# A change to a kernel

A Trainium2 kernel in Tile. Each change is traced through the code before it is run; then its result is given, and at the end why.

## The kernel

This version passes the check below.

~~~python
import math
from contextlib import ExitStack
import numpy as np
import concourse.bass as bass
import concourse.tile as tile
from concourse import mybir
from concourse.masks import make_identity
from concourse._compat import with_exitstack
F32 = mybir.dt.float32
AF = mybir.ActivationFunctionType
ALU = mybir.AluOpType
AX = mybir.AxisListType
PSUM = bass.MemoryType.PSUM
P = 128
EPS = 1e-5
NUM_HEADS = 16
HEAD_DIM = 32
N_GROUP = 4
TOPK_GROUP = 2
TOP_K = 2
def rope_table(seq_len, dim):
    pos = np.arange(seq_len, dtype=np.float32)[:, None]
    div = np.exp(np.arange(0, dim, 2, dtype=np.float32) * np.float32(-math.log(10000.0) / dim))
    angle = (pos * div.astype(np.float32)).astype(np.float64)
    pe = np.zeros((seq_len, dim), dtype=np.float32)
    pe[:, 0::2] = np.sin(angle)
    pe[:, 1::2] = np.cos(angle)
    return np.ascontiguousarray(pe.T)
@with_exitstack
def sandwich_kernel(
    ctx: ExitStack,
    tc: tile.TileContext,
    x: bass.AP,
    w_dkv: bass.AP,
    b_dkv: bass.AP,
    w_dq: bass.AP,
    b_dq: bass.AP,
    w_uk: bass.AP,
    b_uk: bass.AP,
    w_uv: bass.AP,
    b_uv: bass.AP,
    w_uq: bass.AP,
    b_uq: bass.AP,
    w_kr: bass.AP,
    b_kr: bass.AP,
    w_qr: bass.AP,
    b_qr: bass.AP,
    w_o: bass.AP,
    b_o: bass.AP,
    w_router_t: bass.AP,
    e_bias: bass.AP,
    w_up: bass.AP,
    w_down: bass.AP,
    shared_up: bass.AP,
    shared_down: bass.AP,
    pe_t: bass.AP,
    out: bass.AP,
):
    nc = tc.nc
    B, S, D = x.shape
    NE, _, INTER = w_up.shape
    NSH = shared_up.shape[1] // INTER
    NT = S // P
    NK = D // P
    NI = INTER // P
    NPAIR = NUM_HEADS // 2
    PASS = 4
    NTT = PASS * NT
    SCALE = 1.0 / math.sqrt(HEAD_DIM)
    GSZ = NE // N_GROUP
    const = ctx.enter_context(tc.tile_pool(name="const", bufs=1))
    xpool = ctx.enter_context(tc.tile_pool(name="x", bufs=PASS + 1))
    wpool = ctx.enter_context(tc.tile_pool(name="expert", bufs=2))
    small = ctx.enter_context(tc.tile_pool(name="small", bufs=4))
    def load_x(b):
        t = xpool.tile([P, NT, D], F32, tag="x", name=f"x_{b}")
        for i in range(NT):
            nc.sync.dma_start(t[:, i, :], x[b, i * P : (i + 1) * P, :])
        return t
    xs = {0: load_x(0)}
    ident = const.tile([P, P], F32, name="ident")
    make_identity(nc, ident)
    eps_t = const.tile([P, 1], F32, name="eps_t")
    nc.vector.memset(eps_t, EPS)
    def chunked(src, name):
        t = const.tile([P, src.shape[0] // P, src.shape[1]], F32, name=name)
        nc.sync.dma_start(t, src.rearrange("(c p) n -> p c n", p=P))
        return t
    def column(src, name):
        t = const.tile([P, 1], F32, name=name)
        nc.sync.dma_start(t, src.rearrange("(p o) -> p o", o=1))
        return t
    def on_all_partitions(src, name):
        n = src.shape[0]
        t = const.tile([P, n], F32, name=name)
        nc.sync.dma_start(t, src.partition_broadcast(P))
        return t
    def content_weights(w, b, name):
        wt = const.tile([P, NPAIR, 4, HEAD_DIM], F32, name=f"w_{name}")
        nc.vector.memset(wt, 0.0)
        bt = const.tile([P, NPAIR], F32, name=f"b_{name}")
        nc.vector.memset(bt, 0.0)
        wv = w.rearrange("l (p j d) -> l p j d", j=2, d=HEAD_DIM)
        bv = b.rearrange("(p j d) -> j d p", j=2, d=HEAD_DIM)
        for j in range(2):
            nc.sync.dma_start(wt[:, :, 2 * j, :], wv[:, :, j, :])
            with nc.allow_non_contiguous_dma(reason="a bias of 2 KB, once"):
                nc.sync.dma_start(bt[2 * j * HEAD_DIM : (2 * j + 1) * HEAD_DIM, :], bv[j])
        return wt.rearrange("l p s d -> l p (s d)"), bt
    def rope_weights(w, b, name):
        wt = const.tile([P, NK, 4, HEAD_DIM], F32, name=f"w_{name}")
        nc.vector.memset(wt, 0.0)
        bt = const.tile([P, 1], F32, name=f"b_{name}")
        nc.vector.memset(bt, 0.0)
        for s in (1, 3):
            nc.sync.dma_start(wt[:, :, s, :], w.rearrange("(c p) d -> p c d", p=P))
            nc.sync.dma_start(
                bt[s * HEAD_DIM : (s + 1) * HEAD_DIM, :], b.rearrange("(p o) -> p o", o=1)
            )
        return wt.rearrange("l c s d -> l c (s d)"), bt
    wdkv, bdkv = chunked(w_dkv, "wdkv"), column(b_dkv, "bdkv")
    wdq, bdq = chunked(w_dq, "wdq"), column(b_dq, "bdq")
    wkr, bkr = rope_weights(w_kr, b_kr, "kr")
    wqr, bqr = rope_weights(w_qr, b_qr, "qr")
    pe = const.tile([P, S], F32, name="pe")
    nc.vector.memset(pe, 0.0)
    for s in (1, 3):
        nc.sync.dma_start(pe[s * HEAD_DIM : (s + 1) * HEAD_DIM, :], pe_t)
    wuk, buk = content_weights(w_uk, b_uk, "uk")
    wuq, buq = content_weights(w_uq, b_uq, "uq")
    pe_q = const.tile([P, S], F32, name="pe_q")
    nc.vector.tensor_scalar(pe_q, pe, SCALE, None, ALU.mult)
    nc.vector.tensor_scalar(wuq, wuq, SCALE, None, ALU.mult)
    nc.vector.tensor_scalar(buq, buq, SCALE, None, ALU.mult)
    wuv = const.tile([P, D], F32, name="wuv")
    nc.sync.dma_start(wuv, w_uv)
    buv = on_all_partitions(b_uv, "buv")
    wo = chunked(w_o, "wo")
    bo = on_all_partitions(b_o, "bo")
    wr = chunked(w_router_t, "wr")
    ebias = on_all_partitions(e_bias, "ebias")
    tri = const.tile([P, NE, NE], F32, name="tri")
    nc.vector.memset(tri, 0.0)
    for i in range(1, NE):
        nc.vector.memset(tri[:, i, 0:i], 1.0)
    def load_unit(u):
        if u < NSH:
            up = shared_up[:, u * INTER : (u + 1) * INTER]
            down = shared_down[u * INTER : (u + 1) * INTER, :]
        else:
            up, down = w_up[u - NSH], w_down[u - NSH]
        wu = wpool.tile([P, NK, INTER], F32, tag="wu", name=f"wu_{u}")
        wd = wpool.tile([P, NI, D], F32, tag="wd", name=f"wd_{u}")
        nc.sync.dma_start(wu, up.rearrange("(c p) i -> p c i", p=P))
        nc.sync.dma_start(wd, down.rearrange("(c p) d -> p c d", p=P))
        return wu, wd
    def norm_stats(rows, name):
        n = len(rows)
        mv = small.tile([P, n, 2], F32, tag="mv", name=f"mv_{name}")
        for i, r in enumerate(rows):
            st = small.tile([P, 6], F32, tag="st", name=f"st_{name}_{i}")
            nc.vector.bn_stats(st, r)
            nc.vector.bn_aggr(mv[:, i, :], st)
        rstd = small.tile([P, n], F32, tag="rstd", name=f"rstd_{name}")
        nc.scalar.activation(rstd, mv[:, :, 1], AF.Sqrt, bias=eps_t)
        nc.vector.reciprocal(rstd, rstd)
        return mv, rstd
    def normalize(dst, src, mv, rstd, i):
        nc.vector.tensor_scalar(
            dst, src, mv[:, i, 0:1], rstd[:, i : i + 1], ALU.subtract, ALU.mult
        )
    def norm_transposed(xb, pool, psum, dstT, name):
        mv, rstd = norm_stats([xb[:, i, :] for i in range(NT)], name)
        for i in range(NT):
            xn = pool.tile([P, D], F32, tag="xn", name=f"xn_{name}_{i}")
            normalize(xn, xb[:, i, :], mv, rstd, i)
            pt = psum.tile([P, NK, P], F32, tag="t", name=f"pt_{name}_{i}")
            for k in range(NK):
                nc.tensor.transpose(pt[:, k, :], xn[:, k * P : (k + 1) * P], ident)
            nc.scalar.copy(dstT[:, :, i * P : (i + 1) * P], pt)
    def attention(b, pools):
        xb = xs[b]
        sb1, sb2, kqp, pp, cp, ps_s, ps_t, ps_o = pools
        xnT = sb1.tile([P, NK, S], F32, tag="xnT", name=f"xnT_{b}")
        norm_transposed(xb, sb2, ps_t, xnT, f"a{b}")
        def project(w, name):
            ps = ps_o.tile([P, S], F32, tag="o", name=f"ps_{name}_{b}")
            for k in range(NK):
                nc.tensor.matmul(
                    ps, lhsT=w[:, k, :], rhs=xnT[:, k, :], start=(k == 0), stop=(k == NK - 1)
                )
            return ps
        def latent(w, bias, name):
            ps = project(w, name)
            t = sb1.tile([P, S], F32, tag=name, name=f"{name}_{b}")
            nc.scalar.activation(t, ps, AF.Identity, bias=bias)
            return t
        def rope(w, bias, table, name):
            ps = project(w, name)
            t = sb1.tile([P, S], F32, tag=name, name=f"{name}_{b}")
            nc.vector.scalar_tensor_tensor(t, ps, bias, table, ALU.add, ALU.mult)
            return t
        ckv = latent(wdkv, bdkv, "ckv")
        cq = latent(wdq, bdq, "cq")
        kr = rope(wkr, bkr, pe, "kr")
        qr = rope(wqr, bqr, pe_q, "qr")
        v = sb1.tile([P, NT, D], F32, tag="v", name=f"v_{b}")
        for i in range(NT):
            ps = ps_o.tile([P, D], F32, tag="o", name=f"ps_v_{b}_{i}")
            nc.tensor.matmul(ps, lhsT=ckv[:, i * P : (i + 1) * P], rhs=wuv, start=True, stop=True)
            nc.vector.tensor_tensor(v[:, i, :], ps, buv, ALU.add)
        kq = {}
        def pair(p):
            got = []
            for w, bias, c, r, tag in ((wuk, buk, ckv, kr, "k"), (wuq, buq, cq, qr, "q")):
                ps = ps_o.tile([P, S], F32, tag="o", name=f"ps_{tag}_{b}_{p}")
                nc.tensor.matmul(ps, lhsT=w[:, p, :], rhs=c, start=True, stop=True)
                t = kqp.tile([P, S], F32, tag=tag, name=f"{tag}_{b}_{p}")
                nc.vector.scalar_tensor_tensor(t, ps, bias[:, p : p + 1], r, ALU.add, ALU.add)
                got.append(t)
            kq[p] = got
        def scores(p, q2):
            k, q = kq[p]
            tiles = []
            for qt in (2 * q2, 2 * q2 + 1):
                ps = ps_s.tile([P, 2, S], F32, tag="s", name=f"s_{b}_{p}_{qt}")
                for j in range(2):
                    r0 = j * 64
                    nc.tensor.matmul(
                        ps[:, j, :],
                        lhsT=q[r0 : r0 + 64, qt * P : (qt + 1) * P],
                        rhs=k[r0 : r0 + 64, :],
                        start=True,
                        stop=True,
                    )
                tiles.append(ps)
            return tiles
        def softmax(p, q2, tiles):
            got = []
            for qt, ps in zip((2 * q2, 2 * q2 + 1), tiles):
                nmax = small.tile([P, 2], F32, tag="nmax", name=f"nmax_{b}_{p}_{qt}")
                nc.vector.tensor_reduce(nmax, ps, AX.X, ALU.max, negate=True)
                pr = pp.tile([P, 2, S], F32, tag="p", name=f"p_{b}_{p}_{qt}")
                den = small.tile([P, 2], F32, tag="den", name=f"den_{b}_{p}_{qt}")
                for j in range(2):
                    nc.scalar.activation(
                        pr[:, j, :],
                        ps[:, j, :],
                        AF.Exp,
                        bias=nmax[:, j : j + 1],
                        accum_out=den[:, j : j + 1],
                    )
                rden = small.tile([P, 2], F32, tag="rden", name=f"rden_{b}_{p}_{qt}")
                nc.vector.reciprocal(rden, den)
                for j in range(2):
                    nc.gpsimd.tensor_scalar(
                        pr[:, j, :], pr[:, j, :], rden[:, j : j + 1], 1.0, ALU.mult, ALU.mult
                    )
                got.append(pr)
            return got
        def keys_first(p, q2, got):
            if q2 == 0:
                pTs[p] = cp.tile([P, 2, NT, S], F32, tag="pT", name=f"pT_{b}_{p}")
            for qt, pr in zip((2 * q2, 2 * q2 + 1), got):
                for j in range(2):
                    pt = ps_t.tile([P, NT, P], F32, tag="t", name=f"pt_{b}_{p}_{qt}_{j}")
                    for c in range(NT):
                        nc.tensor.transpose(pt[:, c, :], pr[:, j, c * P : (c + 1) * P], ident)
                    to = pTs[p][:, j, :, qt * P : (qt + 1) * P]
                    if j == 0:
                        nc.vector.tensor_copy(to, pt)
                    else:
                        nc.scalar.copy(to, pt)
        def weighted_sum(p, half):
            if p % 2 == 0 and half == 0:
                contexts.append(ps_o.tile([P, S], F32, tag="o", name=f"o_{b}_{p}"))
            o = contexts[-1]
            for c in (2 * half, 2 * half + 1):
                for j in range(2):
                    h = 2 * p + j
                    r0 = (h % 4) * HEAD_DIM
                    nc.tensor.matmul(
                        o[r0 : r0 + HEAD_DIM, :],
                        lhsT=v[:, c, h * HEAD_DIM : (h + 1) * HEAD_DIM],
                        rhs=pTs[p][:, j, c, :],
                        start=(c == 0),
                        stop=(c == NT - 1),
                    )
            if p % 2 == 1 and half == 1:
                t = cp.tile([P, S], F32, tag="ctx", name=f"ctx_{b}_{p}", bufs=NK + 1)
                nc.scalar.copy(t, o)
                contexts[-1] = t
        pTs, contexts, probs = {}, [], {}
        STEPS = 2 * NPAIR
        pair(0)
        pair(1)
        for g in range(STEPS + 3):
            if g < STEPS:
                tiles = scores(g // 2, g % 2)
                probs[g] = softmax(g // 2, g % 2, tiles)
            if g % 2 == 1 and 4 <= g + 1 < STEPS:
                pair((g + 1) // 2)
            if 0 <= g - 3 < STEPS:
                weighted_sum((g - 3) // 2, (g - 3) % 2)
            if 0 <= g - 1 < STEPS:
                keys_first((g - 1) // 2, (g - 1) % 2, probs.pop(g - 1))
        ao = sb1.tile([P, NT, D], F32, tag="ao", name=f"ao_{b}")
        for i in range(NT):
            ps = ps_o.tile([P, D], F32, tag="o", name=f"ps_ao_{b}_{i}")
            for c in range(NK):
                nc.tensor.matmul(
                    ps,
                    lhsT=contexts[c][:, i * P : (i + 1) * P],
                    rhs=wo[:, c, :],
                    start=(c == 0),
                    stop=(c == NK - 1),
                )
            nc.vector.tensor_tensor(ao[:, i, :], ps, bo, ALU.add)
        add_norm(xb, [ao[:, i, :] for i in range(NT)], f"o{b}")
    def add_norm(xb, rows, name):
        mv, rstd = norm_stats(rows, name)
        for i, r in enumerate(rows):
            normalize(r, r, mv, rstd, i)
            nc.gpsimd.tensor_tensor(xb[:, i, :], xb[:, i, :], r, ALU.add)
    def top(values, n, k, per, rp, name):
        shape = [P, per, n, n]
        other = values.unsqueeze(2).to_broadcast(shape)
        this = values.unsqueeze(3).to_broadcast(shape)
        gt = rp.tile(shape, F32, tag=f"gt{n}", name=f"gt_{name}")
        nc.vector.tensor_tensor(gt, other, this, ALU.is_gt)
        eq = rp.tile(shape, F32, tag=f"eq{n}", name=f"eq_{name}")
        nc.vector.tensor_tensor(eq, other, this, ALU.is_equal)
        before = tri[:, 0:n, 0:n].unsqueeze(1).to_broadcast(shape)
        nc.vector.tensor_tensor(eq, eq, before, ALU.mult)
        nc.vector.tensor_tensor(gt, gt, eq, ALU.add)
        chosen = rp.tile([P, per, n], F32, tag=f"chosen{n}", name=f"chosen_{name}")
        nc.vector.tensor_reduce(chosen, gt, AX.X, ALU.add)
        nc.vector.tensor_scalar(chosen, chosen, float(k), None, ALU.is_lt)
        return chosen
    def route(xT, rp, psum, name):
        ps = psum.tile([P, NT, NE], F32, tag="t", name=f"ps_r_{name}")
        for i in range(NT):
            for k in range(NK):
                nc.tensor.matmul(
                    ps[:, i, :],
                    lhsT=xT[:, k, i * P : (i + 1) * P],
                    rhs=wr[:, k, :],
                    start=(k == 0),
                    stop=(k == NK - 1),
                )
        sc = rp.tile([P, NT, NE], F32, tag="sc", name=f"sc_{name}")
        nc.scalar.activation(sc, ps, AF.Sigmoid)
        s = rp.tile([P, NT, NE], F32, tag="s", name=f"s_{name}")
        nc.vector.tensor_tensor(s, sc, ebias.unsqueeze(1).to_broadcast([P, NT, NE]), ALU.add)
        assert GSZ == 4
        sg = s.rearrange("p t (g e) -> p (t g) e", e=GSZ)
        two = rp.tile([P, NT * N_GROUP, 6], F32, tag="two", name=f"two_{name}")
        nc.vector.tensor_tensor(two[:, :, 0:3], sg[:, :, 0:3], sg[:, :, 1:4], ALU.add)
        nc.vector.tensor_tensor(two[:, :, 3:5], sg[:, :, 0:2], sg[:, :, 2:4], ALU.add)
        nc.vector.tensor_tensor(two[:, :, 5:6], sg[:, :, 0:1], sg[:, :, 3:4], ALU.add)
        gs = rp.tile([P, NT, N_GROUP], F32, tag="gs", name=f"gs_{name}")
        nc.vector.tensor_reduce(gs.rearrange("p t g -> p (t g)"), two, AX.X, ALU.max)
        gm = top(gs, N_GROUP, TOPK_GROUP, NT, rp, f"g_{name}")
        gmb = gm.rearrange("p t g -> p (t g)").unsqueeze(2).to_broadcast([P, NT * N_GROUP, GSZ])
        nc.vector.tensor_tensor(sg, sg, gmb, ALU.mult)
        comb = rp.tile([P, NT, NE], F32, tag="comb", name=f"comb_{name}", bufs=PASS)
        nc.vector.tensor_tensor(comb, top(s, NE, TOP_K, NT, rp, f"e_{name}"), sc, ALU.mult)
        total = rp.tile([P, NT], F32, tag="total", name=f"total_{name}")
        nc.vector.tensor_reduce(total, comb, AX.X, ALU.add)
        nc.vector.tensor_scalar(total, total, 1e-20, None, ALU.add)
        nc.vector.reciprocal(total, total)
        nc.vector.tensor_tensor(
            comb, comb, total.unsqueeze(2).to_broadcast([P, NT, NE]), ALU.mult
        )
        return comb
    def ffn(first, units, pools):
        xtp, accp, hp, rp, ps_h, ps_y, ps_t = pools
        xT, comb = [], []
        for g in range(PASS):
            t = xtp.tile([P, NK, S], F32, tag="xT", name=f"xT_{first}_{g}")
            norm_transposed(xs[first + g], hp, ps_t, t, f"f{first + g}")
            xT.append(t)
            comb.append(route(t, rp, ps_t, f"{first + g}"))
        acc = [
            accp.tile([P, NT, D], F32, tag="acc", name=f"acc_{first}_{g}") for g in range(PASS)
        ]
        def hidden(u, g):
            wu = units[u][0]
            hT = hp.tile([P, NI, S], F32, tag="hT", name=f"hT_{first}_{u}_{g}")
            for i in range(NI):
                ps = ps_h.tile([P, S], F32, tag="h", name=f"h_{first}_{u}_{g}_{i}")
                for k in range(NK):
                    nc.tensor.matmul(
                        ps,
                        lhsT=wu[:, k, i * P : (i + 1) * P],
                        rhs=xT[g][:, k, :],
                        start=(k == 0),
                        stop=(k == NK - 1),
                    )
                r = hp.tile([P, S], F32, tag="r", name=f"r_{first}_{u}_{g}_{i}")
                nc.scalar.activation(r, ps, AF.Relu)
                nc.vector.tensor_tensor(hT[:, i, :], r, r, ALU.mult)
            return hT
        def contribute(u, g, hT):
            wd = units[u][1]
            for t in range(NT):
                ps = ps_y.tile([P, D], F32, tag="y", name=f"y_{first}_{u}_{g}_{t}")
                for i in range(NI):
                    nc.tensor.matmul(
                        ps,
                        lhsT=hT[:, i, t * P : (t + 1) * P],
                        rhs=wd[:, i, :],
                        start=(i == 0),
                        stop=(i == NI - 1),
                    )
                a = acc[g][:, t, :]
                if u == 0:
                    nc.vector.tensor_copy(a, ps)
                elif u < NSH:
                    nc.vector.tensor_tensor(a, ps, a, ALU.add)
                else:
                    e = u - NSH
                    nc.vector.scalar_tensor_tensor(
                        a, ps, comb[g][:, t, e : e + 1], a, ALU.mult, ALU.add
                    )
            if u == NSH + NE - 1:
                xb = xs[first + g]
                add_norm(xb, [acc[g][:, t, :] for t in range(NT)], f"y{first + g}")
                for t in range(NT):
                    nc.sync.dma_start(out[first + g, t * P : (t + 1) * P, :], xb[:, t, :])
        waiting = None
        for u in range(NSH + NE):
            for g in range(PASS):
                item = (u, g, hidden(u, g))
                if waiting is not None:
                    contribute(*waiting)
                waiting = item
            if u >= 1 and u + 1 < NSH + NE:
                units[u + 1] = load_unit(u + 1)
        contribute(*waiting)
    for first in range(0, B, PASS):
        units = {}
        with ExitStack() as st:
            def pool(name, bufs, space=None):
                kw = {} if space is None else {"space": space}
                return st.enter_context(tc.tile_pool(name=f"{name}_{first}", bufs=bufs, **kw))
            pools = (
                pool("a_sb1", 1),
                pool("a_sb2", 2),
                pool("a_kq", 3),
                pool("a_p", 4),
                pool("a_c", 2),
                pool("a_ps_s", 2, PSUM),
                pool("a_ps_t", 2, PSUM),
                pool("a_ps_o", 2, PSUM),
            )
            for b in range(first, first + PASS):
                if b not in xs:
                    xs[b] = load_x(b)
                if b + 1 < min(B, first + PASS) and b + 1 not in xs:
                    xs[b + 1] = load_x(b + 1)
                with tc.manual_schedule(engines={mybir.EngineType.PE}):
                    attention(b, pools)
            for u in range(2):
                units[u] = load_unit(u)
        with ExitStack() as st:
            def pool(name, bufs, space=None):
                kw = {} if space is None else {"space": space}
                return st.enter_context(tc.tile_pool(name=f"{name}_{first}", bufs=bufs, **kw))
            pools = (
                pool("f_xT", PASS),
                pool("f_acc", PASS),
                pool("f_h", 2),
                pool("f_r", 2),
                pool("f_ps_h", 3, PSUM),
                pool("f_ps_y", 3, PSUM),
                pool("f_ps_t", 2, PSUM),
            )
            if first + PASS < B:
                xs[first + PASS] = load_x(first + PASS)
            ffn(first, units, pools)
_INS = [
    "L0_attn_x",
    "L0_attn_W_DKV", "L0_attn_b_DKV", "L0_attn_W_DQ", "L0_attn_b_DQ",
    "L0_attn_W_UK", "L0_attn_b_UK", "L0_attn_W_UV", "L0_attn_b_UV",
    "L0_attn_W_UQ", "L0_attn_b_UQ", "L0_attn_W_KR", "L0_attn_b_KR",
    "L0_attn_W_QR", "L0_attn_b_QR", "L0_attn_W_O", "L0_attn_b_O",
    "L0_ffn_router_weight", "L0_ffn_e_bias", "L0_ffn_w_up", "L0_ffn_w_down",
    "L0_ffn_shared_up", "L0_ffn_shared_down",
]
def kernel(**inputs):
    import concourse.bacc as bacc
    from concourse.bass_utils import run_bass_kernel_spmd
    nc = bacc.Bacc("TRN2", target_bir_lowering=False, num_devices=1)
    arrays, args = {}, []
    def give(name, a):
        arrays[name] = np.ascontiguousarray(a)
        args.append(
            nc.dram_tensor(name, a.shape, mybir.dt.from_np(a.dtype), kind="ExternalInput").ap()
        )
    for name in _INS:
        a = np.asarray(inputs[name])
        give(f"in_{name}_dram", a.T if name == "L0_ffn_router_weight" else a)
    shape = tuple(inputs["L0_attn_x"].shape)
    give("pe_dram", rope_table(shape[1], HEAD_DIM))
    args.append(nc.dram_tensor("out_0_dram", shape, F32, kind="ExternalOutput").ap())
    with tile.TileContext(nc) as tc:
        sandwich_kernel(tc, *args)
    r = run_bass_kernel_spmd(nc, [arrays], core_ids=[0])
    return r.results[0]["out_0_dram"]
~~~

## The check

Each version is built for the chip and then run in the instruction-level simulator with its race detector on. The run must end, and the outputs must be finite and agree with the reference within bounds. A version can fail by a data race, a semaphore race, a deadlock, NaN or inf, wrong values, a read of memory that it has not written, or a refusal by the build. The simulator fills memory that was never written with NaN and refuses most reads of bytes that still belong to an earlier tile. Tile gives a tile its slot at its first write; tiles of one tag take their slots in the order in which the code first writes them, while other ready work may be reordered; a deadlock over slots is found when the kernel is built.

## Change 1, to the kernel above

~~~diff
--- before.py
+++ after.py
@@ -64,13 +64,10 @@
     NK = D // P
     NI = INTER // P
     NPAIR = NUM_HEADS // 2
-    PASS = 4
-    NTT = PASS * NT
     SCALE = 1.0 / math.sqrt(HEAD_DIM)
     GSZ = NE // N_GROUP
     const = ctx.enter_context(tc.tile_pool(name="const", bufs=1))
-    xpool = ctx.enter_context(tc.tile_pool(name="x", bufs=PASS + 1))
-    wpool = ctx.enter_context(tc.tile_pool(name="expert", bufs=2))
+    xpool = ctx.enter_context(tc.tile_pool(name="x", bufs=2))
     small = ctx.enter_context(tc.tile_pool(name="small", bufs=4))
     def load_x(b):
         t = xpool.tile([P, NT, D], F32, tag="x", name=f"x_{b}")
@@ -143,17 +140,6 @@
     nc.vector.memset(tri, 0.0)
     for i in range(1, NE):
         nc.vector.memset(tri[:, i, 0:i], 1.0)
-    def load_unit(u):
-        if u < NSH:
-            up = shared_up[:, u * INTER : (u + 1) * INTER]
-            down = shared_down[u * INTER : (u + 1) * INTER, :]
-        else:
-            up, down = w_up[u - NSH], w_down[u - NSH]
-        wu = wpool.tile([P, NK, INTER], F32, tag="wu", name=f"wu_{u}")
-        wd = wpool.tile([P, NI, D], F32, tag="wd", name=f"wd_{u}")
-        nc.sync.dma_start(wu, up.rearrange("(c p) i -> p c i", p=P))
-        nc.sync.dma_start(wd, down.rearrange("(c p) d -> p c d", p=P))
-        return wu, wd
     def norm_stats(rows, name):
         n = len(rows)
         mv = small.tile([P, n, 2], F32, tag="mv", name=f"mv_{name}")
@@ -322,13 +308,14 @@
         for i, r in enumerate(rows):
             normalize(r, r, mv, rstd, i)
             nc.gpsimd.tensor_tensor(xb[:, i, :], xb[:, i, :], r, ALU.add)
-    def top(values, n, k, per, rp, name):
+    def top(values, n, k, per, rp, pp, name):
         shape = [P, per, n, n]
         other = values.unsqueeze(2).to_broadcast(shape)
         this = values.unsqueeze(3).to_broadcast(shape)
-        gt = rp.tile(shape, F32, tag=f"gt{n}", name=f"gt_{name}")
+        mp, tag = (pp, "p") if n == NE else (rp, None)
+        gt = mp.tile(shape, F32, tag=tag or "gt", name=f"gt_{name}")
         nc.vector.tensor_tensor(gt, other, this, ALU.is_gt)
-        eq = rp.tile(shape, F32, tag=f"eq{n}", name=f"eq_{name}")
+        eq = mp.tile(shape, F32, tag=tag or "eq", name=f"eq_{name}")
         nc.vector.tensor_tensor(eq, other, this, ALU.is_equal)
         before = tri[:, 0:n, 0:n].unsqueeze(1).to_broadcast(shape)
         nc.vector.tensor_tensor(eq, eq, before, ALU.mult)
@@ -337,7 +324,7 @@
         nc.vector.tensor_reduce(chosen, gt, AX.X, ALU.add)
         nc.vector.tensor_scalar(chosen, chosen, float(k), None, ALU.is_lt)
         return chosen
-    def route(xT, rp, psum, name):
+    def route(xT, rp, pp, psum, name):
         ps = psum.tile([P, NT, NE], F32, tag="t", name=f"ps_r_{name}")
         for i in range(NT):
             for k in range(NK):
@@ -360,11 +347,12 @@
         nc.vector.tensor_tensor(two[:, :, 5:6], sg[:, :, 0:1], sg[:, :, 3:4], ALU.add)
         gs = rp.tile([P, NT, N_GROUP], F32, tag="gs", name=f"gs_{name}")
         nc.vector.tensor_reduce(gs.rearrange("p t g -> p (t g)"), two, AX.X, ALU.max)
-        gm = top(gs, N_GROUP, TOPK_GROUP, NT, rp, f"g_{name}")
+        gm = top(gs, N_GROUP, TOPK_GROUP, NT, rp, pp, f"g_{name}")
         gmb = gm.rearrange("p t g -> p (t g)").unsqueeze(2).to_broadcast([P, NT * N_GROUP, GSZ])
         nc.vector.tensor_tensor(sg, sg, gmb, ALU.mult)
-        comb = rp.tile([P, NT, NE], F32, tag="comb", name=f"comb_{name}", bufs=PASS)
-        nc.vector.tensor_tensor(comb, top(s, NE, TOP_K, NT, rp, f"e_{name}"), sc, ALU.mult)
+        comb = rp.tile([P, NT, NE], F32, tag="comb", name=f"comb_{name}")
+        chosen = top(s, NE, TOP_K, NT, rp, pp, f"e_{name}")
+        nc.vector.tensor_tensor(comb, chosen, sc, ALU.mult)
         total = rp.tile([P, NT], F32, tag="total", name=f"total_{name}")
         nc.vector.tensor_reduce(total, comb, AX.X, ALU.add)
         nc.vector.tensor_scalar(total, total, 1e-20, None, ALU.add)
@@ -372,113 +360,309 @@
         nc.vector.tensor_tensor(
             comb, comb, total.unsqueeze(2).to_broadcast([P, NT, NE]), ALU.mult
         )
-        return comb
-    def ffn(first, units, pools):
-        xtp, accp, hp, rp, ps_h, ps_y, ps_t = pools
-        xT, comb = [], []
-        for g in range(PASS):
-            t = xtp.tile([P, NK, S], F32, tag="xT", name=f"xT_{first}_{g}")
-            norm_transposed(xs[first + g], hp, ps_t, t, f"f{first + g}")
-            xT.append(t)
-            comb.append(route(t, rp, ps_t, f"{first + g}"))
-        acc = [
-            accp.tile([P, NT, D], F32, tag="acc", name=f"acc_{first}_{g}") for g in range(PASS)
-        ]
-        def hidden(u, g):
-            wu = units[u][0]
-            hT = hp.tile([P, NI, S], F32, tag="hT", name=f"hT_{first}_{u}_{g}")
-            for i in range(NI):
-                ps = ps_h.tile([P, S], F32, tag="h", name=f"h_{first}_{u}_{g}_{i}")
+        return comb, chosen
+    T = B * S
+    REGION = T + P
+    NTILES = (TOP_K * T) // P + NE - 1
+    dram = ctx.enter_context(tc.tile_pool(name="dram", bufs=1, space=bass.MemoryType.DRAM))
+    table = dram.tile([NE * REGION + P, D], F32, name="table")
+    y_rows = dram.tile([NTILES * P, D], F32, name="y_rows")
+    x_rows = dram.tile([T, D], F32, name="x_rows")
+    s_rows = dram.tile([T, D], F32, name="s_rows")
+    keep = ctx.enter_context(tc.tile_pool(name="keep", bufs=1))
+    I32 = mybir.dt.int32
+    slots = [keep.tile([P, NT, TOP_K], I32, name=f"slots_{b}") for b in range(B)]
+    which = keep.tile([P, B * NT, TOP_K, NE], F32, name="which")
+    place = keep.tile([P, B * NT, TOP_K], F32, name="place")
+    weight = keep.tile([P, B * NT, TOP_K], F32, name="weight")
+    counts = [keep.tile([P, NE], F32, name=f"counts_{i}") for i in range(B + 1)]
+    ones = keep.tile([P, P], F32, name="ones")
+    nc.vector.memset(ones, 1.0)
+    nc.vector.memset(counts[0], 0.0)
+    earlier = keep.tile([P, P], F32, name="earlier")
+    nc.gpsimd.memset(earlier, 1.0)
+    nc.gpsimd.affine_select(
+        out=earlier, in_=earlier, pattern=[[1, P]], compare_op=ALU.is_gt, fill=0.0,
+        base=0, channel_multiplier=-1,
+    )
+    eR = keep.tile([P, NE], F32, name="eR")
+    nc.gpsimd.iota(eR, pattern=[[REGION, NE]], base=0, channel_multiplier=0,
+                   allow_small_or_imprecise_dtypes=True)
+    def scatter(dst, idx, src):
+        ins = nc.gpsimd.indirect_dma_start(
+            out=dst,
+            out_offset=bass.IndirectOffsetOnAxis(ap=idx, axis=0),
+            in_=src,
+            in_offset=None,
+        )
+        return ins
+    def assign(b, comb, chosen, xn, rp, psum):
+        cum = rp.tile([P, NT + 1, NE], F32, tag="cum", name=f"cum_{b}")
+        nc.vector.memset(cum[:, 0, :], 0.0)
+        for i in range(NT):
+            nc.vector.tensor_tensor(cum[:, i + 1, :], cum[:, i, :], chosen[:, i, :], ALU.add)
+        ps = psum.tile([P, NT + 1, NE], F32, tag="t", name=f"ps_pos_{b}")
+        nc.tensor.matmul(ps, lhsT=ones, rhs=cum, start=True, stop=False)
+        nc.tensor.matmul(ps[:, 0:NT, :], lhsT=earlier, rhs=chosen, start=False, stop=True)
+        nc.vector.tensor_tensor(counts[b + 1], ps[:, NT, :], counts[b], ALU.add)
+        base = rp.tile([P, NE], F32, tag="base", name=f"base_{b}")
+        nc.vector.tensor_tensor(base, counts[b], eR, ALU.add)
+        slot = rp.tile([P, NT, NE], F32, tag="slot", name=f"slot_{b}")
+        nc.vector.tensor_tensor(
+            slot, ps[:, 0:NT, :], base.unsqueeze(1).to_broadcast([P, NT, NE]), ALU.add
+        )
+        mine = rp.tile([P, NT, NE], F32, tag="mine", name=f"mine_{b}")
+        nc.vector.tensor_tensor(mine, slot, chosen, ALU.mult)
+        pl = place[:, b * NT : (b + 1) * NT, :]
+        total = rp.tile([P, NT], F32, tag="stotal", name=f"stotal_{b}")
+        nc.vector.tensor_reduce(total, mine, AX.X, ALU.add)
+        nc.vector.tensor_reduce(pl[:, :, 1], mine, AX.X, ALU.max)
+        nc.vector.tensor_tensor(pl[:, :, 0], total, pl[:, :, 1], ALU.subtract)
+        nc.vector.tensor_copy(slots[b], pl)
+        for i in range(NT):
+            for j in range(TOP_K):
+                scattered.append(scatter(table[:, :], slots[b][:, i, j : j + 1], xn[:, i, :]))
+        for j in range(TOP_K):
+            wh = which[:, b * NT : (b + 1) * NT, j, :]
+            nc.vector.tensor_tensor(
+                wh, slot, pl[:, :, j].unsqueeze(2).to_broadcast([P, NT, NE]), ALU.is_equal
+            )
+            nc.vector.tensor_tensor(mine, wh, comb, ALU.mult)
+            nc.vector.tensor_reduce(weight[:, b * NT : (b + 1) * NT, j], mine, AX.X, ALU.add)
+    scattered = []
+    def plan(rp):
+        n = counts[B]
+        pads = rp.tile([P, NE], F32, name="pads")
+        nc.vector.tensor_tensor(pads, n, eR, ALU.add)
+        lane = rp.tile([P, 1], F32, name="lane")
+        nc.gpsimd.iota(lane, pattern=[[0, 1]], base=0, channel_multiplier=1,
+                       allow_small_or_imprecise_dtypes=True)
+        zeros = rp.tile([P, D], F32, name="zeros")
+        nc.vector.memset(zeros, 0.0)
+        padi = rp.tile([P, NE], I32, name="padi")
+        nc.vector.tensor_scalar(padi, pads, lane, None, ALU.add)
+        for e in range(NE):
+            scattered.append(scatter(table[:, :], padi[:, e : e + 1], zeros))
+        NQ = T // P
+        steps = rp.tile([P, NTILES + 1], F32, name="steps")
+        nc.gpsimd.iota(steps, pattern=[[1, NTILES + 1]], base=0, channel_multiplier=0,
+                       allow_small_or_imprecise_dtypes=True)
+        full = rp.tile([P, NE], F32, name="full")
+        nc.vector.tensor_scalar(full, n, 1.0 / P, None, ALU.mult)
+        big = rp.tile([P, NE, NQ], F32, name="big_q")
+        nc.vector.tensor_tensor(
+            big,
+            full.unsqueeze(2).to_broadcast([P, NE, NQ]),
+            steps[:, 0:NQ].unsqueeze(1).to_broadcast([P, NE, NQ]),
+            ALU.is_gt,
+        )
+        tiles = rp.tile([P, NE], F32, name="tiles")
+        nc.vector.tensor_reduce(tiles, big, AX.X, ALU.add)
+        ends = rp.tile([P, NE, NE], F32, name="ends")
+        nc.vector.tensor_tensor(
+            ends, tri[:, 0:NE, 0:NE], tiles.unsqueeze(1).to_broadcast([P, NE, NE]), ALU.mult
+        )
+        first = rp.tile([P, NE], F32, name="first")
+        nc.vector.tensor_reduce(first, ends, AX.X, ALU.add)
+        last = rp.tile([P, NE], F32, name="last")
+        nc.vector.tensor_tensor(last, first, tiles, ALU.add)
+        shape = [P, NTILES, NE]
+        at = steps[:, 0:NTILES].unsqueeze(2).to_broadcast(shape)
+        cmp = rp.tile(shape, F32, name="cmp")
+        expert = rp.tile([P, NTILES], F32, name="expert")
+        nc.vector.tensor_tensor(cmp, at, last.unsqueeze(1).to_broadcast(shape), ALU.is_ge)
+        nc.vector.tensor_reduce(expert, cmp, AX.X, ALU.add)
+        begun = rp.tile([P, NTILES], F32, name="begun")
+        nc.vector.tensor_tensor(cmp, at, first.unsqueeze(1).to_broadcast(shape), ALU.is_ge)
+        nc.vector.tensor_tensor(cmp, cmp, first.unsqueeze(1).to_broadcast(shape), ALU.mult)
+        nc.vector.tensor_reduce(begun, cmp, AX.X, ALU.max)
+        row = rp.tile([P, NTILES], F32, name="row")
+        nc.vector.tensor_tensor(row, steps[:, 0:NTILES], begun, ALU.subtract)
+        used = rp.tile([P, NTILES], F32, name="used")
+        nc.vector.tensor_scalar(used, expert, float(NE), float(P), ALU.is_lt, ALU.mult)
+        nc.vector.tensor_tensor(row, row, used, ALU.mult)
+        nc.vector.tensor_scalar(used, expert, float(REGION), None, ALU.mult)
+        lists = rp.tile([P, 2, NTILES], I32, name="lists")
+        nc.vector.tensor_tensor(lists[:, 0, :], row, used, ALU.add)
+        nc.vector.tensor_scalar(lists[:, 1, :], expert, float(NE - 1), None, ALU.min)
+        shift = rp.tile([P, NE], F32, name="shift")
+        nc.vector.scalar_tensor_tensor(shift, first, float(P), eR, ALU.mult, ALU.subtract)
+        shape = [P, B * NT, TOP_K, NE]
+        nc.vector.tensor_tensor(
+            which, which, shift.unsqueeze(1).unsqueeze(1).to_broadcast(shape), ALU.mult
+        )
+        moved = rp.tile([P, B * NT, TOP_K], F32, name="moved")
+        nc.vector.tensor_reduce(moved, which, AX.X, ALU.add)
+        back = keep.tile([P, B * NT, TOP_K], I32, name="back")
+        nc.vector.tensor_tensor(back, moved, place, ALU.add)
+        return lists, back
+    def square(dst, ps, pool, name):
+        r = pool.tile(list(dst.shape), F32, tag="r", name=f"r_{name}")
+        nc.scalar.activation(r, ps, AF.Relu)
+        nc.vector.tensor_tensor(dst, r, r, ALU.mult)
+    def shared(b, xT, hT, finish, hp, psum):
+        NH = NSH * NI
+        for i in range(NH):
+            if i % NI == 0:
+                wsu = hp.tile([P, NK, INTER], F32, tag="wsu", name=f"wsu_{b}_{i}", bufs=2)
+                cols = shared_up[:, i * P : i * P + INTER]
+                nc.sync.dma_start(wsu, cols.rearrange("(c p) i -> p c i", p=P))
+            ps = psum.tile([P, S], F32, tag="o", name=f"h_{b}_{i}")
+            for k in range(NK):
+                nc.tensor.matmul(
+                    ps,
+                    lhsT=wsu[:, k, (i % NI) * P : (i % NI + 1) * P],
+                    rhs=xT[:, k, :],
+                    start=(k == 0),
+                    stop=(k == NK - 1),
+                )
+            square(hT[:, i, :], ps, hp, f"{b}_{i}")
+        for t in range(NT):
+            ps = psum.tile([P, D], F32, tag="o", name=f"y_{b}_{t}")
+            for i in range(NH):
+                nc.tensor.matmul(
+                    ps,
+                    lhsT=hT[:, i, t * P : (t + 1) * P],
+                    rhs=wsd[:, i, :],
+                    start=(i == 0),
+                    stop=(i == NH - 1),
+                )
+            finish(t, ps)
+    def routed(j, row, e, pools):
+        xp, wp, hp, ps_t, ps_h, ps_y = pools
+        xg = xp.tile([P, D], F32, tag="xg", name=f"xg_{j}")
+        nc.sync.dma_start(xg, table[bass.ds(row, P), :])
+        wu = wp.tile([P, NK, INTER], F32, tag="wu", name=f"wu_{j}")
+        wd = wp.tile([P, NI, D], F32, tag="wd", name=f"wd_{j}")
+        nc.sync.dma_start(wu, w_up[bass.ds(e, 1)].rearrange("o (c p) i -> p (o c) i", p=P))
+        nc.sync.dma_start(wd, w_down[bass.ds(e, 1)].rearrange("o (c p) d -> p (o c) d", p=P))
+        pt = ps_t.tile([P, NK, P], F32, tag="t", name=f"pt_g_{j}")
+        for k in range(NK):
+            nc.tensor.transpose(pt[:, k, :], xg[:, k * P : (k + 1) * P], ident)
+        xT = xp.tile([P, NK, P], F32, tag="xT", name=f"xTg_{j}")
+        nc.scalar.copy(xT, pt)
+        ph = ps_h.tile([P, NI, P], F32, tag="h", name=f"hg_{j}")
+        for i in range(NI):
+            for k in range(NK):
+                nc.tensor.matmul(
+                    ph[:, i, :],
+                    lhsT=wu[:, k, i * P : (i + 1) * P],
+                    rhs=xT[:, k, :],
+                    start=(k == 0),
+                    stop=(k == NK - 1),
+                )
+        hT = hp.tile([P, NI, P], F32, tag="hTg", name=f"hTg_{j}")
+        r = hp.tile([P, NI, P], F32, tag="rg", name=f"rg_{j}")
+        nc.scalar.activation(r, ph, AF.Relu)
+        nc.vector.tensor_tensor(hT, r, r, ALU.mult)
+        py = ps_y.tile([P, D], F32, tag="y", name=f"yg_{j}")
+        for i in range(NI):
+            nc.tensor.matmul(
+                py, lhsT=hT[:, i, :], rhs=wd[:, i, :], start=(i == 0), stop=(i == NI - 1)
+            )
+        y = hp.tile([P, D], F32, tag="yg", name=f"ysb_{j}", bufs=3)
+        nc.vector.tensor_copy(y, py)
+        nc.scalar.dma_start(y_rows[j * P : (j + 1) * P, :], y)
+    def combine(b, xb, acc, back, pool):
+        for i in range(NT):
+            c = b * NT + i
+            for j in range(TOP_K):
+                g = pool.tile([P, D], F32, tag="g", name=f"g_{c}_{j}", bufs=4)
+                nc.gpsimd.indirect_dma_start(
+                    out=g,
+                    out_offset=None,
+                    in_=y_rows[:, :],
+                    in_offset=bass.IndirectOffsetOnAxis(ap=back[:, c, j : j + 1], axis=0),
+                )
+                nc.vector.scalar_tensor_tensor(
+                    acc[:, i, :], g, weight[:, c, j : j + 1], acc[:, i, :], ALU.mult, ALU.add
+                )
+        add_norm(xb, [acc[:, i, :] for i in range(NT)], f"y{b}")
+        for i in range(NT):
+            nc.sync.dma_start(out[b, i * P : (i + 1) * P, :], xb[:, i, :])
+    wsd = chunked(shared_down, "wsd")
+    LATE = 1
+    late = {}
+    latep = ctx.enter_context(tc.tile_pool(name="late", bufs=LATE))
+    fh = ctx.enter_context(tc.tile_pool(name="fh", bufs=1))
+    with ExitStack() as st:
+        def pool(name, bufs, space=None):
+            kw = {} if space is None else {"space": space}
+            return st.enter_context(tc.tile_pool(name=name, bufs=bufs, **kw))
+        pools = (
+            pool("a_sb1", 1),
+            pool("a_sb2", 2),
+            pool("a_kq", 2),
+            pool("a_p", 3),
+            pool("a_c", 2),
+            pool("a_ps_s", 2, PSUM),
+            pool("a_ps_t", 2, PSUM),
+            pool("a_ps_o", 2, PSUM),
+        )
+        rp = pool("a_r", 1)
+        for b in range(B):
+            if b not in xs:
+                xs[b] = load_x(b)
+            if b + 1 < B:
+                xs[b + 1] = load_x(b + 1)
+            with tc.manual_schedule(engines={mybir.EngineType.PE}):
+                attention(b, pools)
+            xb = xs.pop(b)
+            for i in range(NT):
+                r0 = b * S + i * P
+                nc.sync.dma_start(x_rows[r0 : r0 + P, :], xb[:, i, :])
+            wait = b >= B - LATE
+            xT = (latep if wait else pools[0]).tile(
+                [P, NK, S], F32, tag="fT" if wait else "xnT", name=f"xT_{b}")
+            xn = pools[0].tile([P, NT, D], F32, tag="ao", name=f"xn_{b}")
+            mv, rstd = norm_stats([xb[:, i, :] for i in range(NT)], f"f{b}")
+            for i in range(NT):
+                normalize(xn[:, i, :], xb[:, i, :], mv, rstd, i)
+                pt = pools[6].tile([P, NK, P], F32, tag="t", name=f"pt_f{b}_{i}")
                 for k in range(NK):
-                    nc.tensor.matmul(
-                        ps,
-                        lhsT=wu[:, k, i * P : (i + 1) * P],
-                        rhs=xT[g][:, k, :],
-                        start=(k == 0),
-                        stop=(k == NK - 1),
-                    )
-                r = hp.tile([P, S], F32, tag="r", name=f"r_{first}_{u}_{g}_{i}")
-                nc.scalar.activation(r, ps, AF.Relu)
-                nc.vector.tensor_tensor(hT[:, i, :], r, r, ALU.mult)
-            return hT
-        def contribute(u, g, hT):
-            wd = units[u][1]
-            for t in range(NT):
-                ps = ps_y.tile([P, D], F32, tag="y", name=f"y_{first}_{u}_{g}_{t}")
-                for i in range(NI):
-                    nc.tensor.matmul(
-                        ps,
-                        lhsT=hT[:, i, t * P : (t + 1) * P],
-                        rhs=wd[:, i, :],
-                        start=(i == 0),
-                        stop=(i == NI - 1),
-                    )
-                a = acc[g][:, t, :]
-                if u == 0:
-                    nc.vector.tensor_copy(a, ps)
-                elif u < NSH:
-                    nc.vector.tensor_tensor(a, ps, a, ALU.add)
-                else:
-                    e = u - NSH
-                    nc.vector.scalar_tensor_tensor(
-                        a, ps, comb[g][:, t, e : e + 1], a, ALU.mult, ALU.add
-                    )
-            if u == NSH + NE - 1:
-                xb = xs[first + g]
-                add_norm(xb, [acc[g][:, t, :] for t in range(NT)], f"y{first + g}")
-                for t in range(NT):
-                    nc.sync.dma_start(out[first + g, t * P : (t + 1) * P, :], xb[:, t, :])
-        waiting = None
-        for u in range(NSH + NE):
-            for g in range(PASS):
-                item = (u, g, hidden(u, g))
-                if waiting is not None:
-                    contribute(*waiting)
-                waiting = item
-            if u >= 1 and u + 1 < NSH + NE:
-                units[u + 1] = load_unit(u + 1)
-        contribute(*waiting)
-    for first in range(0, B, PASS):
-        units = {}
-        with ExitStack() as st:
-            def pool(name, bufs, space=None):
-                kw = {} if space is None else {"space": space}
-                return st.enter_context(tc.tile_pool(name=f"{name}_{first}", bufs=bufs, **kw))
-            pools = (
-                pool("a_sb1", 1),
-                pool("a_sb2", 2),
-                pool("a_kq", 3),
-                pool("a_p", 4),
-                pool("a_c", 2),
-                pool("a_ps_s", 2, PSUM),
-                pool("a_ps_t", 2, PSUM),
-                pool("a_ps_o", 2, PSUM),
-            )
-            for b in range(first, first + PASS):
-                if b not in xs:
-                    xs[b] = load_x(b)
-                if b + 1 < min(B, first + PASS) and b + 1 not in xs:
-                    xs[b + 1] = load_x(b + 1)
-                with tc.manual_schedule(engines={mybir.EngineType.PE}):
-                    attention(b, pools)
-            for u in range(2):
-                units[u] = load_unit(u)
-        with ExitStack() as st:
-            def pool(name, bufs, space=None):
-                kw = {} if space is None else {"space": space}
-                return st.enter_context(tc.tile_pool(name=f"{name}_{first}", bufs=bufs, **kw))
-            pools = (
-                pool("f_xT", PASS),
-                pool("f_acc", PASS),
-                pool("f_h", 2),
-                pool("f_r", 2),
-                pool("f_ps_h", 3, PSUM),
-                pool("f_ps_y", 3, PSUM),
-                pool("f_ps_t", 2, PSUM),
-            )
-            if first + PASS < B:
-                xs[first + PASS] = load_x(first + PASS)
-            ffn(first, units, pools)
+                    nc.tensor.transpose(pt[:, k, :], xn[:, i, k * P : (k + 1) * P], ident)
+                nc.scalar.copy(xT[:, :, i * P : (i + 1) * P], pt)
+            comb, chosen = route(xT, rp, pools[3], pools[6], f"{b}")
+            assign(b, comb, chosen, xn, rp, pools[6])
+            if wait:
+                late[b] = xT
+            else:
+                def finish(t, ps):
+                    y = pools[1].tile([P, D], F32, tag="ysh", name=f"ysh_{b}_{t}")
+                    nc.scalar.copy(y, ps)
+                    nc.sync.dma_start(s_rows[b * S + t * P : b * S + (t + 1) * P, :], y)
+                hT = pools[4].tile([P, NSH * NI, S], F32, tag="pT", name=f"hT_{b}")
+                shared(b, xT, hT, finish, fh, pools[7])
+    with ExitStack() as st:
+        def pool(name, bufs, space=None):
+            kw = {} if space is None else {"space": space}
+            return st.enter_context(tc.tile_pool(name=name, bufs=bufs, **kw))
+        rp = pool("p_r", 1)
+        xp, wp, hp = pool("g_x", 3), pool("g_w", 2), pool("g_h", 2)
+        cp = pool("c", 2)
+        ps_t, ps_h, ps_y = pool("g_ps_t", 2, PSUM), pool("g_ps_h", 2, PSUM), pool("g_ps_y", 2, PSUM)
+        ps_o = pool("g_ps_o", 2, PSUM)
+        lists, back = plan(rp)
+        with tc.manual_schedule(engines={mybir.EngineType.SP}):
+            for j in range(NTILES):
+                row = nc.sync.value_load(lists[0:1, 0, j : j + 1], min_val=0, max_val=NE * REGION)
+                e = nc.sync.value_load(lists[0:1, 1, j : j + 1], min_val=0, max_val=NE - 1)
+                routed(j, row, e, (xp, wp, hp, ps_t, ps_h, ps_y))
+        for b in range(B - LATE, B):
+            acc = cp.tile([P, NT, D], F32, tag="acc", name=f"acc_{b}", bufs=3)
+            hT = cp.tile([P, NSH * NI, S], F32, tag="hT", name=f"hT_{b}", bufs=1)
+            shared(b, late[b], hT, lambda t, ps: nc.scalar.copy(acc[:, t, :], ps), fh, ps_o)
+            late[b] = acc
+        for b in range(B):
+            xb = xpool.tile([P, NT, D], F32, tag="x", name=f"x2_{b}")
+            acc = late[b] if b in late else cp.tile(
+                [P, NT, D], F32, tag="acc", name=f"acc2_{b}", bufs=3)
+            for i in range(NT):
+                r0 = b * S + i * P
+                nc.sync.dma_start(xb[:, i, :], x_rows[r0 : r0 + P, :])
+                if b not in late:
+                    nc.sync.dma_start(acc[:, i, :], s_rows[r0 : r0 + P, :])
+            combine(b, xb, acc, back, cp)
 _INS = [
     "L0_attn_x",
     "L0_attn_W_DKV", "L0_attn_b_DKV", "L0_attn_W_DQ", "L0_attn_b_DQ",
~~~

### Trace

1. The diff, hunk by hunk.
- Constants: `PASS` and `wpool` go; `xpool` gets 2 slots; `load_unit` goes.
- `top`, `route`: the expert `gt`/`eq` move to tag "p" of `a_p`; `chosen` is returned.
- New DRAM tiles `table`, `y_rows`, `x_rows`, `s_rows`; pool `keep`; `earlier`, `eR`.
- `assign`: a new PSUM group in tag "t", slot numbers, indirect scatters into `table`.
- `plan`: zero pads, `lists`, `back`.
- `shared`, `routed` (register-addressed DMAs), `combine` (gathers).
- Main body: `a_kq` 3→2, `a_p` 4→3; tags "xnT", "ao", "pT" reused; second scope with four PSUM pools.

2. Shapes. The input shapes are not printed. `weighted_sum` covers c = 0..3, so NT = 4 and S = 512. `contexts` has 4 entries, so NK = 4 and D = 512. GSZ = 4 gives NE = 16. B, INTER and NSH are unknown. The passing loop makes B a multiple of 4.

3. Does `a_kq` with 2 slots deadlock under the manual PE order? `pair(2)` is written at g = 3, after `scores(1, 1)`. It needs the slot of k_0, last read by `scores(0, 1)` at g = 1. In general `pair(p)` comes at g = 2p−1, and pair p−2 was last read at g = 2p−3. The last, `pair(7)` at g = 13, needs pair 5, last read at g = 11. No cycle forms.

4. Does `a_p` with 3 slots deadlock? Name the tiles A0, A1 (g = 0) and B0, B1 (g = 1).
- g = 0 takes two slots. At g = 1, B0 takes the third and B1 waits for A0.
- A0 is released by the transposes in `keys_first(0, 0)`, which come later at g = 1.
- PE order at g = 1 is `scores`, then those transposes. `scores` needs both "s" slots, freed by the Exp of A0 and A1, which had slots.
- The transposes of A0, j = 0 and 1, use the two "t" slots, both free, so A0 is released without help from ScalarE.
- ScalarE is not in the manual set, so `nc.scalar.copy(to, pt)` is ready work that may pass the blocked Exp of B1. Even in code order, B1's Exp runs once A0 is free.

5. A middle trip, g = 3. PE runs `scores`, `pair(2)`, `weighted_sum(0, 0)`, then the transposes of g = 2's tiles.
- The second Exp of g = 3 waits for the first tile of g = 2, hence for those transposes.
- `pair(2)` takes both "o" slots. `weighted_sum` then needs one back, which VectorE's `scalar_tensor_tensor` frees.
- In code order that instruction follows `reciprocal(rden, den)` of the blocked tile. If VectorE kept code order this would be a cycle. It is not under `manual_schedule`, and the tags "k"/"q" differ from "rden", so the ready instruction may go first.
- At g = 4, the copies of the transposed tiles of g = 3 write `pT_1`, in the second "pT" slot. At g = 5, `pT_2` follows `weighted_sum(1, 0)` in PE order and needs `pT_0`, released at g = 4.
- The cycle depends on reordering and is avoided by it.

6. PSUM space. Scope 1 is unchanged at 4+2+2 banks. `ps_pos` is 5×16×4 = 320 B, inside one bank. Scope 2 has four pools of 2 slots, 8 banks if `ph` (NI×512 B) fits a bank, that is NI ≤ 4. The SBUF total cannot be formed without INTER, NSH and B.

7. The group in `assign`. The first matmul has `start=True` over 80 columns. The second adds onto columns 0..63 with `start=False`. The Trainium skill, "PSUM — Partial Sum Buffer", says a matmul without the first flag adds where the bits are set, and the first matmul set them. `earlier[p, f]` keeps 1 where f − p > 0, so token f counts the chosen tokens on lower partitions. `ones.T @ cum[:, i]` counts earlier tiles, and column NT is the sequence total. Slots are unique per expert.

8. `place`. `mine` has two chosen entries. Max gives the larger and total − max gives the smaller, also when the smaller is 0 (expert 0, first token). The values are small integers, exact in fp32. For `wh`, regions are disjoint because base + position ≤ T < REGION, so only the owning expert matches. `mine` is overwritten only after its reductions.

9. Scatters. Each DMA has 128 distinct rows. Pads cover rows e·REGION + n_e + 0..127, at most e·REGION + T + 127, inside the region and disjoint from token rows. All scatters name `table[:, :]` as the output, and the `xg` load names the same pool tile, so Tile has the read-after-write edge. The list `scattered` is never used, so no ordering comes from it.

10. `plan` for used tiles. `tiles` = ceil(n/128), from n/128 > step over steps 0..NQ−1. `first` is the exclusive prefix through `tri`. `expert` counts the experts with last ≤ j, which skips empty ones. `begun` is the largest first ≤ j; later experts have first ≥ last_e > j. The row is (j − begun)·128 + e·REGION. The last tile of e ends below n_e + 128 and is covered by the pads. `back` = place + first·128 − e·REGION = first·128 + position, the matching row of `y_rows`. These indices agree.

11. Unused tiles: is every j < NTILES backed by written rows? NTILES = 2T/128 + 15 is the upper bound of Σ ceil(n_e/128). The sum reaches it only if total padding is 15×128 = 1920 rows. With about 64 rows of padding per expert the padding is near 1024, so about 7 tiles stay unused.
- For such j, `expert` = 16, `used` = 0 in `is_lt`, so `row` = 0, and then `used = expert * REGION` gives `lists[:, 0, j]` = 16·REGION.
- `table` has `NE * REGION + P` rows, so the read of `table[bass.ds(row, P), :]` is in bounds.

12. Who writes rows NE·REGION .. NE·REGION+127? Token scatters stay below e·REGION + T for e ≤ 15. `for e in range(NE)` writes pads only for e = 0..15, and the highest pad row is 15·REGION + T + 127 = 16·REGION − 1. No other line writes `table`. So `nc.sync.dma_start(xg, table[bass.ds(row, P), :])` reads memory never written, which the simulator holds as NaN.

13. Where the NaN goes. `xg` feeds the transposes, `xT`, `ph`, Relu, `hT`, `py`, and the rows j·128.. of `y_rows`. `back` points only at first·128 + position of real tokens, never at those rows, so `out` would stay finite. The NaN does pass through TensorE, PSUM and ScalarE on the way. The check lists both the unwritten read and NaN on the way as failures. The read comes first. The stated refusal covers bytes of an earlier tile, whereas fresh DRAM is NaN-filled, so the event may surface as NaN. Whether a NaN that never reaches an output stops the run, the Trainium skill does not say.

14. Remaining places.
- `finish` closes over `b` but runs within the same trip.
- "acc" has 3 slots: `acc_{B-1}` holds one until the end, and the others rotate through two.
- `xn` takes the "ao" slot after `add_norm` has read `ao`; `xT_b`, but for the last sequence's, takes "xnT" after the projections.
- `x_rows` and `s_rows` are written before the reload.
- GpSimd touches no PSUM operand.
- `value_load` runs on SP, which issues the three register-addressed DMAs; the register budget for NTILES unrolled trips is not printed.

15. Weighing. The build risks (SBUF, registers, the cycle of step 5) are possible but not shown by the printed lines. The read in step 12 happens on every schedule for any ordinary routing. It may be harmless, since the results are discarded, but the bytes are unwritten and the values that then travel through the engines are NaN. The forecast is a failure at the first unused tile, most likely reported as NaN turning up on the way.

Verdict before the run: it produces NaN or inf (chance of passing: 30 in 100).

### Result

The version produced NaN or inf.

~~~text
NonfiniteError: table_155 has 65536 nan elements, 100%
~~~

## Trying a fix

Steps 11 and 12 found it. The 65536 NaN elements of `table_155` are one whole 128 × 512 load into `xg`, matching the block at `NE * REGION` that unused tiles read. A repair can write those 128 rows; `plan` already has a suitable `zeros` tile.

~~~diff
--- before.py
+++ after.py
@@ -440,4 +440,5 @@
         zeros = rp.tile([P, D], F32, name="zeros")
         nc.vector.memset(zeros, 0.0)
+        nc.sync.dma_start(table[NE * REGION : NE * REGION + P, :], zeros)
         padi = rp.tile([P, NE], I32, name="padi")
         nc.vector.tensor_scalar(padi, pads, lane, None, ALU.add)
~~~

The added DMA covers the rows NE·REGION to NE·REGION+127 exactly, and Tile orders it before the later loads of the same tile. Unused tiles then compute zeros, and no token row changes. It adds no tile or slot. What remains is a later fault hidden by this one, such as in the gathers or the reloads; the build has already passed with nearly the same instructions. Chance of passing: 85 in 100.

The patched version passed the check.

The run confirms that writing the 128 rows at `NE * REGION` suffices; the patched version was not run on a chip. The patch cures the unwritten read and gives up no part of the change, at the cost of one more DMA. Another place is the first row of `lists`: with `expert` limited to NE − 1 in the product with `REGION` alone, as its second row limits it, unused tiles would read expert 15's first 128 rows, which tokens and pads always write.

## Why change 1 failed

The rule that decides the case is that NaN in what a DMA load reads from a float DRAM tile stops the run even if no output depends on it. It comes from the message: this load is the only line that reads `table`, so the run stopped there.

Before the change no tile was loaded from a data-dependent row of a DRAM tile. The loads took inputs at fixed places, so there were no spare trips.

On a chip the stale bytes would be computed and discarded (not run), so only the checker objects.

The trace in hindsight. Steps 11 and 12 decided it, and both hold. Step 13 says that the check lists NaN on the way; the printed check says only "NaN or inf".

The result settles step 13's doubt: a NaN that never reaches an output does stop the run. It is reported on `table`, before the engines that steps 13 and 15 followed it through. The count agrees with D = 512 from step 2. The first run got past the build, so the build doubts are closed: slot cycles (steps 3 to 5), SBUF space and NI ≤ 4 (step 6), registers (step 14). The patched version passed, so no later fault was hidden behind the first.

Step 11's "about 7 tiles" was a guess about routing; the result shows only that at least one tile is unused.

To carry over. When a fixed number of trips covers a data-dependent count and the spare trips are pointed at a dummy region of a DRAM tile, compute that region's rows and find the line that writes them before the first read, even if the results are discarded.
